# A change to a kernel

A Trainium2 kernel in raw Bass. Each change is traced through the code before it is run; then its result is given, and at the end why.

## The inputs

From the reference program:

~~~python
kernel_name = 'mk_decoder_postln_d2_seqx_r4_39d455'
~~~

The reference program's inputs, by name, type and shape:

~~~text
x: float32 [8, 256, 256]
ctx_768: float32 [8, 77, 192]
L0_attn_W_in: float32 [1024, 256]
L0_attn_conv_w: float32 [512, 4]
L0_attn_conv_b: float32 [512]
L0_attn_W_xproj: float32 [544, 512]
L0_attn_D: float32 [512]
L0_attn_W_out: float32 [256, 512]
L0_xattn_Wq: float32 [256, 1024]
L0_xattn_Wk: float32 [192, 1024]
L0_xattn_Wv: float32 [192, 1024]
L0_xattn_Wo: float32 [1024, 256]
L0_xattn_bo: float32 [256]
L0_ffn_w12: float32 [8, 512, 256]
L0_ffn_w3: float32 [8, 256, 256]
L0_ffn_shared_w1: float32 [1024, 256]
L0_ffn_shared_w2: float32 [1024, 256]
L0_ffn_shared_w3: float32 [256, 1024]
L0_ffn_router_w: float32 [8, 256]
L0_ffn_expert_bias: float32 [8]
L1_attn_w_qkv: float32 [768, 256]
L1_attn_w_out: float32 [256, 256]
L1_attn_b_out: float32 [256]
L1_xattn_Wq: float32 [256, 1024]
L1_xattn_Wk: float32 [192, 1024]
L1_xattn_Wv: float32 [192, 1024]
L1_xattn_Wo: float32 [1024, 256]
L1_xattn_bo: float32 [256]
L1_ffn_g_info: float32 [12, 2, 256]
L1_ffn_W_qkv: float32 [256, 768]
L1_ffn_W_proj: float32 [256, 256]
L1_ffn_b_proj: float32 [256]
~~~

## The kernel

This version passes the check below. Parts that the changes do not touch are left out, as marked.

~~~python
from contextlib import ExitStack
from itertools import chain
import numpy as np
import concourse.bass as bass
from concourse import mybir
F32 = mybir.dt.float32
F32R = mybir.dt.float32r
BF16 = mybir.dt.bfloat16
F16 = mybir.dt.float16
LIFT = float(10 * np.log(2.0))
ALU = mybir.AluOpType
ACT = mybir.ActivationFunctionType
AX = mybir.AxisListType
RMAX = bass.bass_isa.ReduceOp.max
P = 128
B, S, D, CK, CD = 8, 256, 256, 77, 192
H = 16
NE = 8
REG = 5
BIG = float(2.0 ** 100)
EPS = 1e-5
A = slice(None)
# ... lines 23 to 35 left out
    at, out = 0, {}
# ... lines 37 to 42 left out
P1, N1 = places(LAY1)
P1F, N1F = places(LAY1F)
PR, NR = places(LAYR)
PC, NC_ = places(LAYC)
class Signal:
    def __init__(self, sem, steps):
        self.sem, self.n = sem, 0
        self.value = {s: k + 1 for k, s in enumerate(steps)}
    def at(self, *step):
        return self.sem, self.value[step]
    def up(self, *step):
        self.n += 1
        assert self.value[step] == self.n, (step, self.n)
        return self.sem
class Stream:
    pass
def part(t, pl, name, c=None):
    a, n = pl[name]
    v = t[:, a:a + n]
    return v if c is None else v.rearrange("p (c n) -> p c n", c=c)
def pair_of(t, pl, name, c):
    return part(t[0], pl, name, c), part(t[1], pl, name, c)
def cols(t, *idx):
    return tuple(v[idx] for v in t)
def mm3(pe, o, l, r, start, stop):
    pe.matmul(o, l[0], r[0], start=start, stop=False)
    pe.matmul(o, l[0], r[1], start=False, stop=False)
    return pe.matmul(o, l[1], r[0], start=False, stop=stop)
def pause(n):
    for _ in range(n):
        yield
# ... lines 74 to 80 left out
    for _ in chain(first, second):
# ... lines 82 to 92 left out
    for _ in beside(gens):
        pass
def program(nc, x_in, ctx_in, w0_in, w0f_in, wu_in, wr_in, w1_in, w1f_in, const_in, out, keep):
    es = ExitStack()
    with es:
        def sb(name, n, dt=F32, scope=es):
            return scope.enter_context(nc.sbuf_tensor(name, [P, n], dt))
        def sem(name):
            return es.enter_context(nc.semaphore(name))
# ... lines 102 to 116 left out
        for i in range(2):
# ... lines 118 to 120 left out
            st.ps = es.enter_context(nc.psum_tensor(f"ps{i}", [P, 2048], F32))
# ... lines 122 to 128 left out
        def bank(st, i, n=512):
            return st.ps[:, 512 * i:512 * i + n]
        def pair(st, i):
            return st.ps[:, 1024 * i:1024 * (i + 1)]
# ... lines 133 to 139 left out
        w1, w1_raw = weights("w1", N1, phw)
        w1f = sb("w1f", N1F, F32, phw)
# ... lines 142 to 164 left out
        LN = ["add", "bs0", "bs1", "ba", "ln"]
        W0 = ("win", "wxp", "wout", "wq", "wo")
        w0_hi = Signal(sem("w0_hi"), [(n,) for n in W0])
        w0_lo_v = Signal(sem("w0_lo_v"), [("win",)])
        w0_lo_p = Signal(sem("w0_lo_p"), [(n,) for n in W0[1:]])
        ctx_pad = Signal(sem("ctx_pad"), [("pad",)])
        rw = {e: Signal(sem(f"rw_{e}"), [("rw",)]) for e in ("hi", "lo")}
        unit = {e: Signal(sem(f"unit_{e}"), [(n,) for n in range(NU)]) for e in ("hi", "lo")}
        W1A = [*range(0, N1, 960), "wp"]
        w1s = {e: Signal(sem(f"w1_{e}"), [(a,) for a in W1A]) for e in ("hi", "lo")}
        gsum = Signal(sem("guide"), [("sq",), ("gg",)])
        pick = Signal(sem("choose"), [(k,) for k in range(12)])
        pick_all = Signal(sem("choose_all"), [("max",)])
        CONV = [f"cv{k}{c}" for k in (3, 2, 1, 0) for c in range(4)]
        G4 = range(4)
# ... lines 180 to 195 stand in the diff
            for b in batches:
# ... lines 197 to 208 stand in the diff
            for t in MOE:
                if prev is not None:
# ... lines 211 to 214 left out
        def moe_dve(i):
            o = [(b, "xT") for b in streams[i].batches]
# ... lines 217 to 227 left out
        for st in streams:
            i, bs = st.i, st.batches
            st.l0_pe = Signal(sem(f"l0_pe{i}"), steps(["xT", "xb", "z", "proj", "bc", "y"], bs))
            st.l0_act = Signal(sem(f"l0_act{i}"), steps(["xT", "xb", "z", "xc", "xr", "B", "abs", "exp", "ln", "y"], bs))
# ... lines 232 to 234 left out
            for L in range(2):
# ... lines 236 to 238 left out
                st.x_pool[L] = Signal(sem(f"x{L}_pool{i}"), [(b, s) for b in bs for s in xpool(L, b)])
            st.moe_pe = Signal(sem(f"moe_pe{i}"), [(b, "xT") for b in bs] + moe_pe())
            st.gate_pe = Signal(sem(f"gate_pe{i}"), [(b, "sc") for b in bs])
            st.moe_act = Signal(sem(f"moe_act{i}"), [(b, "xT") for b in bs] + [(*t, s) for t in MOE for s in ("silu", "hi")])
            st.gate_act = Signal(sem(f"gate_act{i}"), [(b, "th") for b in bs])
            st.moe_dve = Signal(sem(f"moe_dve{i}"), moe_dve(i))
            st.moe_pool = Signal(sem(f"moe_pool{i}"), [(*t, "lo") for t in MOE])
            st.n_dve = Signal(sem(f"n_dve{i}"), steps(["bs0", "bs1", "ba", "ln"], bs))
            st.n_pool = Signal(sem(f"n_pool{i}"), steps(["ve", "rs"], bs))
            st.a_pe = Signal(sem(f"a_pe{i}"), steps(A1PE, bs))
            st.a_act = Signal(sem(f"a_act{i}"), steps(A1ACT, bs))
            st.a_dve = Signal(sem(f"a_dve{i}"), steps(A1DVE, bs))
            st.a_pool = Signal(sem(f"a_pool{i}"), steps(["z0", "z", "bias", "ve", "rs"], bs))
            st.q_pe = Signal(sem(f"q_pe{i}"), steps(["xT", "qkv"], bs))
            st.q_act = Signal(sem(f"q_act{i}"), steps(["xT", "c0", "c1", "c2"], bs))
# ... lines 254 to 261 stand in the diff
            a = 0 if phase == 4 else 3072
            return tuple(st.r[phase][:, a + 512 * i:a + 512 * (i + 1)].rearrange("p (k n) -> p k n", k=2) for i in range(2))
        def k2(v):
            return v.rearrange("p (k n) -> p k n", k=2)
# ... lines 266 to 312 left out
        def f_views(st, b):
            v = Stream()
            m, r, n = st.m[4], st.r[4], b // 2 % 2
            attn_views(v, st, m, r, 6144, 9216)
            v.vas = [m[:, a:a + 1024].rearrange("p (k h n) -> p k h n", k=2, h=16) for a in (4096, 5120)]
            v.va = v.vas[n]
            v.rawf = m[:, 10752:12288]
            v.raw = k2(v.rawf)
            v.qs = m[0:8, 12288:12800].rearrange("p (h n) -> p h n", h=16)
            v.qx, v.qx2, v.nx, v.ox_ = (m[:, a:a + 128].rearrange("p (c n) -> p c n", c=4) for a in (12800, 12928, 13056, 13184))
            v.px = m[:, 13312:13568].rearrange("p (a n) -> p a n", a=4)
            v.xo = m[:, 13568:13632].rearrange("p (a n) -> p a n", a=4)
            v.os = m[0:8, 13632:13888].rearrange("p (h n) -> p h n", h=16)
            v.rx = m[:, 13888:13892]
            return v
        sim, gg, pos = small[:, 0:16], small[:, 16:32], small[:, 32:48]
# ... lines 329 to 332 left out
        wao, wfq, wfp = pair_of(w1, P1, "wqkv", 2), pair_of(w1, P1, "fqkv", 2), pair_of(wp, {"p": (0, 512)}, "p", 2)
        def ln_room(st, room=None):
# ... lines 335 to 359 left out
        def _(sp):
# ... lines 361 to 410 left out
        def _(pe):
            def tp(o, i, n=128):
                return pe.transpose(o, i, ident[0:n, 0:n])
            def values(st, b, L, o, i):
                v = x_views(st, L)
                for k, (w_, a) in enumerate(v.vw):
                    m = pe.matmul(o[0:CK, :], ctxT[:, a + b * CP:a + b * CP + CK], w_[:, i * 512:(i + 1) * 512], start=k == 0, stop=k == 1)
                m.then_inc(st.x_pe[L].up(b, f"v{i}"), 1)
# ... lines 419 to 430 left out
            def l0(st, b):
# ... lines 432 to 437 left out
                xT = xT_of(st, 1)
# ... lines 439 to 482 left out
                for j in range(2):
                    for k in range(4):
                        m = mm3(pe, bank(st, 3)[:, j * 256:(j + 1) * 256], cols(v.yr, A, k, slice(j * 128, (j + 1) * 128)), cols(v.wout, A, k), k == 0, k == 3)
                m.then_inc(sig.up(b, "y"), 1)
            def xattn(st, b, L):
                v, sig, act_, dve_ = x_views(st, L), st.x_pe[L], st.x_act[L], st.x_dve[L]
                mix_dve = st.a_dve if L else st.l0_dve
                xT = xT_of(st, 3 if L else 1)
# ... lines 491 to 497 stand in the diff
                    pe.wait_ge(*mix_dve.at(b, "add"))
                    keys(st, b, L, bank(st, 1), 1)
# ... lines 500 to 505 left out
                pe.wait_ge(*dve_.at(b, "xT"))
# ... lines 507 to 625 left out
            def gating(st):
                for g, b in enumerate(st.batches):
# ... lines 628 to 635 left out
                    m.then_inc(st.gate_pe.up(b, "sc"), 1)
# ... lines 637 to 640 left out
            def qkv(st, b, w, sig, dve_):
                xT = xT_of(st, 3)
                pe.wait_ge(*dve_.at(b, "xT"))
                for j in range(2):
                    for k in range(2):
                        mm3(pe, bank(st, 2 + j), cols(xT, A, k, slice(j * 128, (j + 1) * 128)), cols(w, A, k, slice(0, 512)), k == 0, k == 1)
                for j in range(2):
# ... lines 648 to 670 stand in the diff
                m.then_inc(sig.up(b, "t2"), 1)
# ... lines 672 to 678 stand in the diff
                            r = 32 * a
                            m = pe.matmul(bank(st, a)[:, 256 * k:256 * k + 256], v.kT[r:r + 32, c, 128 * k:128 * k + 128], v.qT[r:r + 32, c, :], start=True, stop=True)
                    m.then_inc(sig.up(b, f"s{c}"), 1)
                    yield
                    pe.wait_ge(*act_.at(b, f"e{c}"))
                    for k in range(2):
                        for a in range(4):
                            m = pe.matmul(bank(st, c)[32 * a:32 * a + 32, 0:256], v.va[:, k, 4 * c + a, :], w[:, a, k, :], start=k == 0, stop=k == 1)
                    m.then_inc(sig.up(b, f"o{c}"), 1)
            def turn_out(st, b, v, sig):
                for c in range(4):
# ... lines 690 to 705 stand in the diff
                v, sig, act_, dve_ = a_views(st), st.a_pe, st.a_act, st.a_dve
                pe.wait_ge(*st.n_dve.at(b, "ln"))
                turn_x(st, b, sig)
                yield
                if b >= 2:
# ... lines 711 to 721 stand in the diff
                turn_maxima(st, b, v, sig)
                yield
                yield from attend(st, b, v, sig, act_, dve_)
                yield
                pe.wait_ge(*dve_.at(b, "ot3"))
# ... lines 727 to 733 stand in the diff
                turn_x(st, b, st.q_pe)
                yield
                qkv(st, b, wfq, st.q_pe, st.q_dve)
                yield
            def second(st):
                for b in st.batches:
                    yield from a1(st, b)
# ... lines 741 to 744 left out
                    yield
            together([second(st) for st in streams])
# ... lines 747 to 765 stand in the diff
                        r = 32 * a
                        m = pe.matmul(bank(st, a)[32 * c:32 * c + 32, 0:256], v.qx[r:r + 32, c, :], v.kT[r:r + 32, c, :], start=True, stop=True)
                m.then_inc(sig.up(b, "xm"), 1)
                yield
                pe.wait_ge(*dve_.at(b, "nx"))
                tp(bank(st, 0)[:, 0:128], v.nx.rearrange("p c n -> p (c n)")).then_inc(sig.up(b, "x2"), 1)
                yield
                pe.wait_ge(*dve_.at(b, "x2"))
# ... lines 774 to 778 left out
                m.then_inc(sig.up(b, "xs"), 1)
                yield
# ... lines 781 to 802 stand in the diff
                    yield
            together([fa_all(st) for st in streams])
        @block.scalar
        def _(act):
            def copy(o, i):
                return act.activation(o, i, ACT.Copy)
            def turned_x(st, b, hi, pe_, sig):
                act.wait_ge(*pe_.at(b, "xT"))
                copy(hi, k2(bank(st, 0))).then_inc(sig.up(b, "xT"), 1)
            def split0(name):
                a, n = P0[name]
                act.wait_ge(d_w0[name], 16)
                copy(w0[0][:, a:a + n], w0_raw[:, a:a + n]).then_inc(w0_hi.up(name), 1)
# ... lines 816 to 957 left out
            def attend(st, b, v, sig, pe_):
                for c in range(4):
                    yield
                    act.wait_ge(*pe_.at(b, f"s{c}"))
                    act.activation(v.P, st.ps[:, :], ACT.Exp, scale=0.25).then_inc(sig.up(b, f"e{c}"), 1)
            def turned_heads(st, b, o, i, sig, pe_, step):
                act.wait_ge(*pe_.at(b, "t" + step[1:]))
                copy(o.rearrange("p c n -> p (c n)"), pair(st, i)).then_inc(sig.up(b, step), 1)
            def project_out(st, b, v, sig, pe_):
                act.wait_ge(*pe_.at(b, "oT"))
                copy(v.oT[0], k2(bank(st, 2))).then_inc(sig.up(b, "oT"), 1)
            def a1(st, b):
# ... lines 970 to 987 left out
            def fq(st, b):
# ... lines 989 to 994 left out
                for j in range(2):
                    copy(qkv[:, j, 0:512], bank(st, 2 + j)).then_inc(sig.up(b, f"c{j}"), 1)
                copy(qkv[:, :, 512:768], k2(bank(st, 1))).then_inc(sig.up(b, "c2"), 1)
                yield
            def second(st):
                for b in st.batches:
                    yield from a1(st, b)
# ... lines 1002 to 1006 left out
            together([second(st) for st in streams])
# ... lines 1008 to 1028 stand in the diff
                    yield
            together([fa_all(st) for st in streams])
        @block.vector
        def _(dve):
            def tt(o, a, b_, op):
                return dve.tensor_tensor(o, a, b_, op)
            def ts(o, a, s1, s2, op0, op1=None):
                if op1 is None:
                    return dve.tensor_scalar(o, a, s1, None, op0)
                return dve.tensor_scalar(o, a, s1, s2, op0, op1)
            def stt(o, a, s, b_, op0, op1):
                return dve.scalar_tensor_tensor(out=o, in0=a, scalar=s, in1=b_, op0=op0, op1=op1)
            def reduce(o, i, op, **kw):
                return dve.tensor_reduce(o, i, AX.X, op, **kw)
# ... lines 1043 to 1045 left out
            def layernorm(st, b, sig, pool_, ps=None, room=None):
                xb = xb_of(b)
                s6, mv, rs = ln_room(st, room)
                if ps is not None:
                    tt(xb, ps, xb, ALU.add).then_inc(sig.up(b, "add"), 1)
                    yield
                    dve.wait_ge(*sig.at(b, "add"))
                for j in range(2):
                    dve.bn_stats(s6[:, j, :], xb[:, j, :]).then_inc(sig.up(b, f"bs{j}"), 1)
                for j in range(2):
                    yield
                    dve.wait_ge(*sig.at(b, f"bs{j}"))
                    g = dve.bn_aggr(mv[:, j, :], s6[:, j, :])
                g.then_inc(sig.up(b, "ba"), 1)
                yield
                dve.wait_ge(*pool_.at(b, "rs"))
                for j in range(2):
                    n = ts(xb[:, j, :], xb[:, j, :], mv[:, j, 0:1], rs[:, j:j + 1], ALU.subtract, ALU.mult)
                n.then_inc(sig.up(b, "ln"), 1)
            def l0(st, b):
# ... lines 1066 to 1091 left out
                def values(i):
                    dve.wait_ge(*xpe.at(b, f"v{i}"))
                    dve.tensor_copy(xv.V[:, 512 * i:512 * i + 512], bank(st, 1)[0:CK, :]).then_inc(xsig.up(b, f"v{i}"), 1)
# ... lines 1095 to 1125 left out
            def xattn(st, b, L):
# ... lines 1127 to 1130 left out
                def shift(u):
                    dve.wait_ge(*pe_.at(b, f"s{u}"))
                    src = pair(st, u % 2).rearrange("p (a n) -> p a n", a=2)[:, :, 0:308].rearrange("p a (h n) -> p a h n", h=4)
                    mx = v.mx[u].rearrange("p (a h) -> p a h", a=2)
                    reduce(mx, src, ALU.max).then_inc(sig.up(b, f"m{u}"), 1)
                    dve.wait_ge(*sig.at(b, f"m{u}"))
                    tt(v.Pf[u].rearrange("p (a h n) -> p a h n", a=2, h=4), src, mx.unsqueeze(3).to_broadcast([P, 2, 4, CK]), ALU.subtract).then_inc(sig.up(b, f"u{u}"), 1)
                def sums(u):
                    dve.wait_ge(*act_.at(b, f"e{u}"))
                    reduce(v.rc[u], v.Pf[u].rearrange("p (h n) -> p h n", h=8), ALU.add).then_inc(sig.up(b, f"n{u}"), 1)
                    dve.wait_ge(*sig.at(b, f"n{u}"))
                    dve.reciprocal(v.rc[u], v.rc[u]).then_inc(sig.up(b, f"r{u}"), 1)
                shift(0)
# ... lines 1144 to 1151 stand in the diff
                sums(3)
                yield
                for g in G4:
                    yield
                    dve.wait_ge(*act_.at(b, f"o{g}"))
                    tt(v.OT[1][:, 2 * g:2 * g + 2], k2(bank(st, 2 + g % 2)), v.OT[0][:, 2 * g:2 * g + 2].bitcast(F32), ALU.subtract).then_inc(sig.up(b, f"o{g}"), 1)
                    yield
                dve.wait_ge(*pe_.at(b, "y"))
                dve.wait_ge(*st.x_pool[L].at(b, "bias"))
# ... lines 1161 to 1182 left out
            def down(st, turn):
# ... lines 1184 to 1191 left out
                for t in range(4):
                    tile = 4 * half + t
                    xs, y = x[:, tile, :], pair(st, pr)[:, 256 * t:256 * (t + 1)]
# ... lines 1195 to 1211 left out
            def gating(st):
                sm, sig = st.sm, st.moe_dve
                sc, v, cmp1, cmp2, rank = sm[:, 32:48], sm[:, 48:64], sm[:, 80:208], sm[:, 208:336], sm[:, 336:352]
                rb = part(wr, PR, "rb")
                for b in st.batches:
# ... lines 1217 to 1235 left out
                    reduce(rank, cmp1.rearrange("p (a f) -> p a f", f=8), ALU.add).then_inc(sig.up(b, "rk"), 1)
                    dve.wait_ge(*sig.at(b, "rk"))
                    stt(gates[:, 16 * b:16 * b + 16], rank, 2.0, sc, ALU.is_lt, ALU.mult).then_inc(sig.up(b, "gate"), 1)
                    yield
            together([*[moe(st) for st in streams], *[gating(st) for st in streams]])
            def norm_only(st, b):
                yield from layernorm(st, b, st.n_dve, st.n_pool, room=n_room(st))
                yield
            for st in streams:
                dve.wait_ge(*st.moe_dve.at(NU - 1, 1, "acc"))
            together([norm_only(st, st.batches[0]) for st in streams])
            last_moe(dve)
            dve.wait_ge(d_w1f, 16)
            gvec = part(w1f, P1F, "g")
            tt(gsq, gvec, gvec, ALU.mult).then_inc(gsum.up("sq"), 1)
# ... lines 1251 to 1263 stand in the diff
            def out_of(st, b, v, sig, pe_, c):
                dve.wait_ge(*pe_.at(b, f"o{c}"))
                dve.tensor_copy(v.OT[:, c, :], bank(st, c)[:, 0:256]).then_inc(sig.up(b, f"ot{c}"), 1)
            def divide(st, b, v, sig, pe_):
                dve.wait_ge(*pe_.at(b, "t3"))
                src = pair(st, 0).rearrange("p (j h n) -> p j h n", j=2, h=16)
# ... lines 1270 to 1283 stand in the diff
                yield
                dve.wait_ge(*pe_.at(b, "qkv"))
                dve.wait_ge(*st.a_pool.at(b, "z"))
                qk = pair(st, 1).rearrange("p (j h n) -> p j h n", j=2, h=32)
                tt(v.t1, qk, ropec.unsqueeze(2).to_broadcast([P, 2, 32, 16]), ALU.mult).then_inc(sig.up(b, "c"), 1)
                for j in range(2):
                    yield
                    if j:
                        dve.wait_ge(*sig.at(b, "t0"))
                    tt(v.t2[:, :, 0:8], qk[:, j, :, 8:16], ropes[:, j, 0:8].unsqueeze(1).to_broadcast([P, 32, 8]), ALU.mult)
                    tt(v.t2[:, :, 8:16], qk[:, j, :, 0:8], ropes[:, j, 8:16].unsqueeze(1).to_broadcast([P, 32, 8]), ALU.mult).then_inc(sig.up(b, f"a{j}"), 1)
# ... lines 1295 to 1300 stand in the diff
                yield from norm_only(st, b + 2) if b + 2 < B else pause(4)
                yield
# ... lines 1303 to 1306 left out
                divide(st, b, v, sig, pe_)
                yield
                yield from project_out(st, b, v, sig, pe_, act_, st.a_pool, st.a_pool.at(b, "bias"))
            def fq(st, b):
                sig, pe_, act_, m = st.q_dve, st.q_pe, st.q_act, st.m[3]
                qkv, sq, qg = k2(m[:, 2560:4096]), k2(m[:, 7168:7680]), k2(m[:, 7680:8192])
                qq, dq = k2(st.sm[:, 32:64]), k2(st.sm[:, 64:96])
# ... lines 1314 to 1317 left out
                tt(sq, qv, qv, ALU.mult).then_inc(sig.up(b, "sq"), 1)
                tt(qg, qv, gvec.unsqueeze(1).to_broadcast([P, 2, 256]), ALU.mult).then_inc(sig.up(b, "qg"), 1)
                yield
                dve.wait_ge(*sig.at(b, "qg"))
                reduce(qq, sq.rearrange("p j (h n) -> p j h n", h=16), ALU.add)
                reduce(dq, qg.rearrange("p j (h n) -> p j h n", h=16), ALU.add).then_inc(sig.up(b, "dq"), 1)
                yield
                dve.wait_ge(*sig.at(b, "dq"))
# ... lines 1326 to 1336 stand in the diff
                    yield from a1(st, b)
                    yield
# ... lines 1339 to 1344 left out
            ts(sim, sim, 1.0 / 16.0, None, ALU.mult).then_inc(pick.up(0), 1)
            dve.wait_ge(*pick.at(0))
            tt(tmp16, sim, vm, ALU.mult).then_inc(pick.up(1), 1)
            dve.wait_ge(*pick.at(1))
            stt(tmpb, vmi, -BIG, tmp16, ALU.mult, ALU.add)
            stt(tmp16, vmi, BIG, tmp16, ALU.mult, ALU.add).then_inc(pick.up(2), 1)
# ... lines 1351 to 1361 left out
            tt(pos, pos, vm, ALU.mult).then_inc(pick.up(7), 1)
# ... lines 1363 to 1365 left out
            tt(tmpb, pos, vmi, ALU.add).then_inc(pick.up(8), 1)
            dve.wait_ge(*pick.at(8))
            ts(qf[:, :, 0], tmpb, -BIG, None, ALU.mult).then_inc(pick.up(9), 1)
            ts(qf[:, :, 1], tmpb, BIG, -BIG, ALU.mult, ALU.add).then_inc(pick.up(10), 1)
# ... lines 1370 to 1372 left out
            def front(st, b):
                v, sig, pe_ = f_views(st, b), st.f_dve, st.f_pe
                vraw = v.raw[:, :, 512:768].rearrange("p j (h n) -> p j h n", h=16)
# ... lines 1376 to 1382 stand in the diff
                yield
                dve.wait_ge(*pick.at(11))
                for j in range(2):
                    dve.tensor_copy(v.QK[:, j, 0:16, 20:22], qf[:, 2 * b + j, :].unsqueeze(1).to_broadcast([P, 16, 2]))
                    t = dve.tensor_copy(v.QK[:, j, 16:32, 20:22], kf[:, 2 * b + j, :].unsqueeze(1).to_broadcast([P, 16, 2]))
# ... lines 1388 to 1390 left out
                dve.tensor_copy(v.qs, v.QK[0:8, 0, 0:16, :]).then_inc(sig.up(b, "qx"), 1)
                dve.wait_ge(*sig.at(b, "qx"))
                dve.tensor_copy(v.qs[:, :, 20:22], qxf[0:8, 2 * b, :].unsqueeze(1).to_broadcast([8, 16, 2])).then_inc(sig.up(b, "xq"), 1)
                yield
            def fa(st, b):
# ... lines 1396 to 1400 left out
                dve.wait_ge(*pe_.at(b, "xm"))
                reduce(v.nx[:, :, 16], st.ps[:, :].rearrange("p (a n) -> p a n", a=4)[:, :, 0:256], ALU.max, negate=True).then_inc(sig.up(b, "nx0"), 1)
                yield
                dve.wait_ge(*sig.at(b, "nx0"))
                dve.tensor_copy(v.nx[:, :, 17:20], v.nx[:, :, 16:17].to_broadcast([P, 4, 3])).then_inc(sig.up(b, "nx"), 1)
                yield
                dve.wait_ge(*pe_.at(b, "x2"))
                tt(v.qx2, bank(st, 0)[:, 0:128].rearrange("p (c n) -> p c n", c=4), v.qx, ALU.add).then_inc(sig.up(b, "x2"), 1)
                yield
                yield from maxima_of(st, b, v, sig, pe_)
                yield
                nxt = front(st, b + 2) if b + 2 < B else iter(())
                for c in range(4):
                    next(nxt, None)
# ... lines 1415 to 1443 stand in the diff
                    yield
            together([fa_all(st) for st in streams])
        @block.gpsimd
        def _(pool):
# ... lines 1448 to 1451 left out
            def add_bias(st, b, bias, pe_, sig):
                pool.wait_ge(*pe_.at(b, "xT"))
                for j in range(2):
                    t = pool.tensor_tensor(x[:, 2 * b + j, :], x[:, 2 * b + j, :], bias, ALU.add)
                t.then_inc(sig.up(b, "bias"), 1)
            def layernorm(st, b, dve_, sig, room=None):
                s6, mv, rs = ln_room(st, room)
                yield
                pool.wait_ge(*dve_.at(b, "ba"))
                pool.tensor_scalar(rs, mv[:, :, 1], EPS, None, ALU.add).then_inc(sig.up(b, "ve"), 1)
                yield
                pool.wait_ge(*sig.at(b, "ve"))
                pool.tensor_tensor(rs, rs, mhalf[:, 0:2], ALU.pow).then_inc(sig.up(b, "rs"), 1)
                yield
# ... lines 1466 to 1521 left out
            def weights1():
                yield
                yield
                for a in range(0, N1, 960):
                    pool.wait_ge(*w1s["hi"].at(a))
                    pool.tensor_tensor(w1[1][:, a:a + 960], w1_raw[:, a:a + 960], w1[0][:, a:a + 960].bitcast(F32), ALU.subtract).then_inc(w1s["lo"].up(a), 1)
# ... lines 1528 to 1533 left out
            def norm_only(st, b):
                yield from layernorm(st, b, st.n_dve, st.n_pool, n_room(st))
                yield
            together([norm_only(st, st.batches[0]) for st in streams])
            last_moe(pool)
            pool.wait_ge(d_w1f, 16)
# ... lines 1540 to 1545 stand in the diff
                pool.memset(v.QK[:, :, :, 16:32], 0.0)
                pool.memset(v.va[:, :, :, 17:32], 0.0)
                pool.memset(v.va[:, :, :, 16:17], 1.0).then_inc(sig.up(b, "z0"), 1)
                yield
                pool.wait_ge(*sig.at(b, "z0"))
# ... lines 1551 to 1565 stand in the diff
                yield
                pool.wait_ge(*st.q_dve.at(b, "gq"))
                pool.tensor_tensor(qq, qq, k2(mhalf), ALU.pow).then_inc(sig.up(b, "pow"), 1)
                yield
            def second(st):
                for b in st.batches:
                    yield from a1(st, b)
# ... lines 1573 to 1618 left out
def kernel(**inputs):
# ... lines 1620 to 1639 left out
    up = np.concatenate([w12, s12], 0).transpose(2, 0, 1, 3).reshape(P, NU, 1024)
# ... lines 1641 to 1643 left out
    w1 = np.concatenate([rows(a["L1_attn_w_qkv"].T), rows(a["L1_attn_w_out"].T), rows(a["L1_xattn_Wq"]), rows(a["L1_xattn_Wo"]),
                         rows(a["L1_ffn_W_qkv"]), rows(a["L1_ffn_W_proj"])], 1)
    w1f = np.concatenate([kv(a["L1_xattn_Wk"], a["L1_xattn_Wv"]), all_rows(a["L1_attn_b_out"]), all_rows(a["L1_xattn_bo"]),
# ... lines 1647 to 1662 left out
~~~

## The check

Each version is built for the chip and then run in the instruction-level simulator with its race detector on. The run must end, and the outputs must be finite and agree with the reference within bounds. A version can fail by a data race, a semaphore race, a deadlock, NaN or inf, wrong values, a read of memory that it has not written, or a refusal by the build. The simulator fills memory that was never written with NaN and refuses most reads of bytes that still belong to an earlier tile. The race detector takes semaphore waits and drains, with what follows from them, as order. Queue order serves between TensorE's matmuls and transposes, except in the row-tile case below; on another engine it does not order a compute instruction's write after an earlier compute instruction's read, whatever the distance. It also counts as data races, when nothing orders them, two engines on one PSUM bank and 32-partition quadrant, reads included; two matmuls from different row tiles of one tiling mode into one bank and quadrant; and two Pool instructions in which different Q7 cores both read or both write the same 16 partitions, the cores being counted from each operand's start partition. A wait on an engine's compute instruction covers its earlier compute instructions. Most reads of SBUF or PSUM bytes last written under another tensor's name are refused, padding included.

## Change 1, to the kernel above

~~~diff
--- before.py
+++ after.py
@@ -180,16 +180,16 @@
         XPE = ["v0", "v1", "k0", "k1", "xT", "q0", "q1", "s0", "s1", "s2", "s3", "t0", "t1", "o0", "t2", "o1", "t3", "o2", "o3", "y"]
         KV = ["v0", "v1", "k0", "k1"]
         XACT = ["xT", "q0", "q1", "e0", "e1", "e2", "e3", "t0", "t1", "o0", "t2", "o1", "t3", "o2", "o3"]
-        XDVE = ["xT", "m0", "u0", "m1", "u1", "n0", "r0", "m2", "u2", "n1", "r1", "m3", "u3", "n2", "r2", "n3", "r3", "o0", "o1", "o2", "o3", *LN]
+        XDVE = ["xT", "m0", "u0", "m1", "u1", "n0", "r0", "n1", "r1", "m2", "u2", "m3", "u3", "n2", "r2", "n3", "r3", "o0", "o1", "o2", "o3", *LN]
         def xpool(L, b):
             return [*(["kz"] if L or b < 2 else []), "bias", "p0", "p1", "p2", "p3", "ve", "rs"]
         def steps(names, batches, *head):
             return [(*head, b, s) for b in batches for s in names]
-        MX, EXP = [f"mx{c}" for c in G4], [f"e{c}" for c in G4]
+        MX, NM, EXP = [f"mx{c}{j}" for c in G4 for j in range(2)], [f"nm{c}{j}" for c in G4 for j in range(2)], [f"e{c}" for c in G4]
         SPE = [f"{w}{c}" for c in G4 for w in "so"]
         A1PE = ["xT", "qkv", "tk", "tq", *MX, "t2", *SPE, "t3", "oT", "y"]
         A1ACT = ["xT", "va", "Tk", "Tq", *EXP, "oT"]
-        A1DVE = ["xT", "c", "a0", "t0", "a1", "t1", *[f"nm{c}" for c in G4], "T2", *[f"ot{c}" for c in G4], "rc", "on", "oT", *LN]
+        A1DVE = ["xT", "c", "a0", "t0", "a1", "t1", *NM, "T2", *[f"ot{c}" for c in G4], "rc", "on", "oT", *LN]
         FFRONT = ["q", "v", "f", "qx", "xq"]
         def ffn_dve(batches):
             o = []
@@ -197,12 +197,28 @@
                 nxt = [(b + 2, s) for s in FFRONT] if b + 2 < B else [None] * 5
                 if b < 2:
                     o += [(b, s) for s in FFRONT]
-                o += [(b, s) for s in ("nx0", "nx", "x2", "nm0", "nm1", "nm2", "nm3", "T2")]
+                o += [(b, s) for s in ("nx0", "nx", "x2", *NM, "T2")]
                 o += [nxt[0], (b, "ot0"), nxt[1], (b, "ot1"), nxt[2], (b, "ot2"), nxt[3], nxt[4]]
-                o += [(b, s) for s in ("ot3", "xo", "rc", "on", "xr", "xn", "xc", "ov", "oh", "oT", *LN)]
+                o += [(b, s) for s in ("ot3", "xr", "xn", "xc", "rc", "on", "ov", "oT", *LN)]
             return [s for s in o if s is not None]
-        FPE = ["tk", "tq", "xt", "xm", "x2", "xs", *MX, "t2", *SPE, "xo", "t3", "oT", "y"]
-        FACT = ["Tk", "Tq", "xe", "ex", *EXP, "oT"]
+        def ffn_pe(batches):
+            o = []
+            for b in batches:
+                if b < 2:
+                    o += [(b, s) for s in ("tqa", "tk", "tq", "xt")]
+                o += [(b, s) for s in ("xm", "x2", "xs", *MX, "t2", "xo", *SPE, "x3", "t3")]
+                nxt = [(b + 2, s) for s in ("tqa", "tk", "tq", "xt")] if b + 2 < B else []
+                o += [*nxt[0:1], (b, "oT"), *nxt[1:2], (b, "y"), *nxt[2:]]
+            return o
+        def ffn_act(batches):
+            o = []
+            for b in batches:
+                if b < 2:
+                    o += [(b, s) for s in ("Tqa", "Tk", "Tq", "xe")]
+                o += [(b, s) for s in ("ex", "xo", *EXP)]
+                nxt = [(b + 2, s) for s in ("Tqa", "Tk", "Tq", "xe")] if b + 2 < B else []
+                o += [*nxt[0:1], (b, "oT"), *nxt[1:]]
+            return o
         MOE = [(n, k) for n in range(NU) for k in range(2)]
         def moe_pe():
             o, prev = [], None
@@ -254,8 +270,8 @@
             st.q_dve = Signal(sem(f"q_dve{i}"), steps(["xT", "sq", "qg", "dq", "gq", "sc", "sim"], bs))
             st.q_pool = Signal(sem(f"q_pool{i}"), steps(["bias", "pow"], bs))
             st.nm_pool = Signal(sem(f"nm_pool{i}"), [("zero",)])
-            st.f_pe = Signal(sem(f"f_pe{i}"), steps(FPE, bs))
-            st.f_act = Signal(sem(f"f_act{i}"), steps(FACT, bs))
+            st.f_pe = Signal(sem(f"f_pe{i}"), ffn_pe(bs))
+            st.f_act = Signal(sem(f"f_act{i}"), ffn_act(bs))
             st.f_dve = Signal(sem(f"f_dve{i}"), ffn_dve(bs))
             st.f_pool = Signal(sem(f"f_pool{i}"), [("z",), ("clean",), *steps(["ve", "rs"], bs)])
         def xT_of(st, phase):
@@ -491,7 +507,6 @@
                 if not L:
                     pe.wait_ge(*w0_lo_p.at("wo"))
                 if L:
-                    values(st, b, L, bank(st, 0), 0)
                     values(st, b, L, bank(st, 2), 1)
                     keys(st, b, L, bank(st, 3), 0)
                     yield
@@ -648,23 +663,22 @@
                     for k in range(2):
                         m = mm3(pe, bank(st, 1)[:, j * 256:(j + 1) * 256], cols(xT, A, k, slice(j * 128, (j + 1) * 128)), cols(w, A, k, slice(512, 768)), k == 0, k == 1)
                 m.then_inc(sig.up(b, "qkv"), 1)
-            def turn_heads(st, o, v, h0, step):
+            def turn_heads(o, v, h0, cs, js):
+                for c in cs:
+                    for j in js:
+                        m = tp(o[:, c * 256 + j * 128:c * 256 + (j + 1) * 128], v.QK[:, j, h0 + 4 * c:h0 + 4 * c + 4, :].rearrange("p h n -> p (h n)"))
+                return m
+            def maxima_of(st, b, v, sig, dve_):
                 for c in range(4):
                     for j in range(2):
-                        m = tp(o[:, c * 256 + j * 128:c * 256 + (j + 1) * 128], v.QK[:, j, h0 + 4 * c:h0 + 4 * c + 4, :].rearrange("p h n -> p (h n)"))
-                m.then_inc(step, 1)
-            def maxima_of(st, b, v, sig, dve_):
-                for c in range(4):
-                    yield
-                    if c:
-                        pe.wait_ge(*dve_.at(b, f"nm{c - 1}"))
-                    for j in range(2):
+                        if c:
+                            pe.wait_ge(*dve_.at(b, f"nm{c - 1}{j}"))
                         for a in range(4):
                             r = 32 * a
                             m = pe.matmul(bank(st, a)[:, 256 * j:256 * j + 256], v.qT[r:r + 32, c, 128 * j:128 * j + 128], v.kT[r:r + 32, c, :], start=True, stop=True)
-                    m.then_inc(sig.up(b, f"mx{c}"), 1)
-                    yield
-                pe.wait_ge(*dve_.at(b, "nm3"))
+                        m.then_inc(sig.up(b, f"mx{c}{j}"), 1)
+                        yield
+                pe.wait_ge(*dve_.at(b, "nm31"))
             def turn_maxima(st, b, v, sig):
                 for j in range(2):
                     m = tp(bank(st, 1)[:, 128 * j:128 * j + 128], v.NM[:, j, :, :].rearrange("p a n -> p (a n)"))
@@ -672,7 +686,8 @@
             def attend(st, b, v, sig, act_, dve_):
                 w = v.P.rearrange("p (a k n) -> p a k n", a=4, k=2)
                 for c in range(4):
-                    yield
+                    if c:
+                        yield
                     pe.wait_ge(*dve_.at(b, f"ot{c - 1}" if c else "T2"))
                     for k in range(2):
                         for a in range(4):
@@ -690,16 +705,16 @@
                     for j in range(2):
                         m = tp(bank(st, j)[:, 128 * c:128 * c + 128], v.OT[:, c, 128 * j:128 * j + 128])
                 m.then_inc(sig.up(b, "t3"), 1)
-            def project_out(st, b, v, w, sig, dve_):
+            def turn_o(st, b, v, sig):
                 for c in range(2):
                     for j in range(2):
                         m = tp(bank(st, 2)[:, c * 256 + j * 128:c * 256 + (j + 1) * 128], v.o[:, j, c * 128:(c + 1) * 128])
                 m.then_inc(sig.up(b, "oT"), 1)
-                yield
+            def project_out(st, b, v, w, sig, dve_, o):
                 pe.wait_ge(*dve_.at(b, "oT"))
                 for j in range(2):
                     for c in range(2):
-                        m = mm3(pe, bank(st, 1)[:, j * 256:(j + 1) * 256], cols(v.oT, A, c, slice(j * 128, (j + 1) * 128)), cols(w, A, c), c == 0, c == 1)
+                        m = mm3(pe, o[:, j * 256:(j + 1) * 256], cols(v.oT, A, c, slice(j * 128, (j + 1) * 128)), cols(w, A, c), c == 0, c == 1)
                 m.then_inc(sig.up(b, "y"), 1)
                 yield
             def a1(st, b):
@@ -711,11 +726,16 @@
                     pe.wait_ge(*st.q_act.at(b - 2, "c2"))
                 qkv(st, b, wao, sig, dve_)
                 yield
-                pe.wait_ge(*dve_.at(b, "t1"))
+                pe.wait_ge(*dve_.at(b, "t0"))
                 pe.wait_ge(*st.a_pool.at(b, "z"))
                 pe.wait_ge(*act_.at(b, "va"))
-                turn_heads(st, pair(st, 0), v, 16, sig.up(b, "tk"))
-                turn_heads(st, pair(st, 1), v, 0, sig.up(b, "tq"))
+                turn_heads(pair(st, 0), v, 16, G4, [0])
+                turn_heads(pair(st, 1), v, 0, [0, 1], [0])
+                yield
+                pe.wait_ge(*dve_.at(b, "t1"))
+                turn_heads(pair(st, 0), v, 16, G4, [1]).then_inc(sig.up(b, "tk"), 1)
+                turn_heads(pair(st, 1), v, 0, [0, 1], [1])
+                turn_heads(pair(st, 1), v, 0, [2, 3], [0, 1]).then_inc(sig.up(b, "tq"), 1)
                 yield
                 pe.wait_ge(*act_.at(b, "Tq"))
                 yield from maxima_of(st, b, v, sig, dve_)
@@ -727,7 +747,11 @@
                 turn_out(st, b, v, sig)
                 yield
                 pe.wait_ge(*dve_.at(b, "on"))
-                yield from project_out(st, b, v, pair_of(w1, P1, "wao", 2), sig, dve_)
+                turn_o(st, b, v, sig)
+                yield
+                values(st, b, 1, bank(st, 0), 0)
+                yield
+                yield from project_out(st, b, v, pair_of(w1, P1, "wao", 2), sig, dve_, bank(st, 1))
                 yield
             def fq(st, b):
                 pe.wait_ge(*st.x_dve[1].at(b, "ln"))
@@ -747,19 +771,12 @@
             last_q(pe)
             def fa(st, b):
                 v, sig, act_, dve_ = f_views(st, b), st.f_pe, st.f_act, st.f_dve
+                if b < 2:
+                    for _ in early(st, b):
+                        pass
+                yield
                 if b >= 2:
                     pe.wait_ge(*dve_.at(b - 2, "add"))
-                pe.wait_ge(*st.f_pool.at("clean"))
-                pe.wait_ge(*dve_.at(b, "f"))
-                turn_heads(st, pair(st, 0), v, 16, sig.up(b, "tk"))
-                turn_heads(st, pair(st, 1), v, 0, sig.up(b, "tq"))
-                yield
-                pe.wait_ge(*act_.at(b, "Tk"))
-                pe.wait_ge(*dve_.at(b, "xq"))
-                for c in range(4):
-                    m = tp(bank(st, 0)[:, 32 * c:32 * c + 8], v.qs[:, 4 * c:4 * c + 4, :].rearrange("p h n -> p (h n)"), 8)
-                m.then_inc(sig.up(b, "xt"), 1)
-                yield
                 pe.wait_ge(*act_.at(b, "xe"))
                 for c in range(4):
                     for a in range(4):
@@ -781,22 +798,47 @@
                 pe.wait_ge(*act_.at(b, "ex"))
                 yield from maxima_of(st, b, v, sig, dve_)
                 turn_maxima(st, b, v, sig)
-                yield
-                yield from attend(st, b, v, sig, act_, dve_)
-                pe.wait_ge(*act_.at(b, "e3"))
                 for c in range(4):
                     for k in range(2):
                         for a in range(4):
                             m = pe.matmul(bank(st, 0)[32 * a:32 * a + 32, 8 * c:8 * c + 8], v.va[:, k, 4 * c + a, :], v.px[:, a, 32 * k + 8 * c:32 * k + 8 * c + 8], start=k == 0, stop=k == 1)
                 m.then_inc(sig.up(b, "xo"), 1)
                 yield
-                pe.wait_ge(*dve_.at(b, "xo"))
-                tp(bank(st, 2)[:, 0:128], v.ox_.rearrange("p c n -> p (c n)"))
+                pe.wait_ge(*act_.at(b, "xo"))
+                yield from attend(st, b, v, sig, act_, dve_)
+                tp(bank(st, 2)[:, 0:128], v.ox_.rearrange("p c n -> p (c n)")).then_inc(sig.up(b, "x3"), 1)
+                yield
+                pe.wait_ge(*dve_.at(b, "ot3"))
                 turn_out(st, b, v, sig)
                 yield
-                pe.wait_ge(*dve_.at(b, "oh"))
-                yield from project_out(st, b, v, wfp, sig, dve_)
-                yield
+                nxt = early(st, b + 2) if b + 2 < B else iter(())
+                next(nxt, None)
+                yield
+                pe.wait_ge(*dve_.at(b, "ov"))
+                turn_o(st, b, v, sig)
+                yield
+                next(nxt, None)
+                yield
+                yield from project_out(st, b, v, wfp, sig, dve_, bank(st, 2))
+                yield
+                next(nxt, None)
+                yield
+            def early(st, b):
+                v, sig, act_, dve_ = f_views(st, b), st.f_pe, st.f_act, st.f_dve
+                pe.wait_ge(*st.f_pool.at("clean"))
+                pe.wait_ge(*dve_.at(b, "f"))
+                turn_heads(bank(st, 3), v, 0, [0, 1], [0, 1]).then_inc(sig.up(b, "tqa"), 1)
+                yield
+                if b >= 2:
+                    pe.wait_ge(*dve_.at(b - 2, "on"))
+                turn_heads(pair(st, 0), v, 16, G4, [0, 1]).then_inc(sig.up(b, "tk"), 1)
+                yield
+                pe.wait_ge(*act_.at(b, "Tk"))
+                turn_heads(bank(st, 1), v, 8, [0, 1], [0, 1]).then_inc(sig.up(b, "tq"), 1)
+                pe.wait_ge(*dve_.at(b, "xq"))
+                for c in range(4):
+                    m = tp(bank(st, 0)[:, 32 * c:32 * c + 8], v.qs[:, 4 * c:4 * c + 4, :].rearrange("p h n -> p (h n)"), 8)
+                m.then_inc(sig.up(b, "xt"), 1)
             def fa_all(st):
                 for b in st.batches:
                     yield from fa(st, b)
@@ -1008,21 +1050,39 @@
             last_q(act)
             def fa(st, b):
                 v, sig, pe_, dve_ = f_views(st, b), st.f_act, st.f_pe, st.f_dve
+                if b < 2:
+                    for _ in early(st, b):
+                        pass
+                yield
+                act.wait_ge(*pe_.at(b, "xs"))
+                act.activation(v.px, st.ps[:, :].rearrange("p (a n) -> p a n", a=4)[:, :, 0:64], ACT.Exp, scale=0.25).then_inc(sig.up(b, "ex"), 1)
+                yield
+                act.wait_ge(*pe_.at(b, "xo"))
+                copy(v.ox_[:, :, 0:8], bank(st, 0)[:, 0:32].rearrange("p (c n) -> p c n", c=4)).then_inc(sig.up(b, "xo"), 1)
+                yield
+                yield from attend(st, b, v, sig, pe_)
+                nxt = early(st, b + 2) if b + 2 < B else iter(())
+                yield
+                next(nxt, None)
+                yield
+                project_out(st, b, v, sig, pe_)
+                yield
+                next(nxt, None)
+                yield
+                next(nxt, None)
+                yield
+            def early(st, b):
+                v, sig, pe_ = f_views(st, b), st.f_act, st.f_pe
                 act.wait_ge(*st.f_pool.at("clean"))
+                act.wait_ge(*pe_.at(b, "tqa"))
+                copy(v.qT[:, 0:2, :], bank(st, 3).rearrange("p (c n) -> p c n", c=2)).then_inc(sig.up(b, "Tqa"), 1)
+                yield
                 turned_heads(st, b, v.kT, 0, sig, pe_, "Tk")
-                turned_heads(st, b, v.qT, 1, sig, pe_, "Tq")
-                yield
+                yield
+                act.wait_ge(*pe_.at(b, "tq"))
+                copy(v.qT[:, 2:4, :], bank(st, 1).rearrange("p (c n) -> p c n", c=2)).then_inc(sig.up(b, "Tq"), 1)
                 act.wait_ge(*pe_.at(b, "xt"))
                 copy(v.qx[:, :, 0:8], bank(st, 0)[:, 0:128].rearrange("p (c n) -> p c n", c=4)[:, :, 0:8]).then_inc(sig.up(b, "xe"), 1)
-                yield
-                act.wait_ge(*pe_.at(b, "xs"))
-                act.activation(v.px, st.ps[:, :].rearrange("p (a n) -> p a n", a=4)[:, :, 0:64], ACT.Exp, scale=0.25).then_inc(sig.up(b, "ex"), 1)
-                yield
-                yield
-                yield from attend(st, b, v, sig, pe_)
-                yield
-                project_out(st, b, v, sig, pe_)
-                yield
             def fa_all(st):
                 for b in st.batches:
                     yield from fa(st, b)
@@ -1144,8 +1204,8 @@
                 shift(1)
                 yield
                 sums(0)
+                sums(1)
                 shift(2)
-                sums(1)
                 shift(3)
                 yield
                 sums(2)
@@ -1251,13 +1311,13 @@
             dve.wait_ge(*gsum.at("sq"))
             reduce(gg, gsq.rearrange("p (h n) -> p h n", h=16), ALU.add).then_inc(gsum.up("gg"), 1)
             def maxima_of(st, b, v, sig, pe_):
+                dve.wait_ge(*st.nm_pool.at("zero"))
                 for c in range(4):
-                    yield
-                    dve.wait_ge(*st.nm_pool.at("zero"))
-                    dve.wait_ge(*pe_.at(b, f"mx{c}"))
-                    reduce(v.NM[:, :, :, 16 + c].rearrange("p j a -> p a j"), st.ps[:, :].rearrange("p (a j n) -> p a j n", a=4, j=2),
-                           ALU.max, negate=True).then_inc(sig.up(b, f"nm{c}"), 1)
-                    yield
+                    for j in range(2):
+                        dve.wait_ge(*pe_.at(b, f"mx{c}{j}"))
+                        reduce(v.NM[:, j, :, 16 + c], st.ps[:, :].rearrange("p (a j n) -> p a j n", a=4, j=2)[:, :, j, :],
+                               ALU.max, negate=True).then_inc(sig.up(b, f"nm{c}{j}"), 1)
+                        yield
                 dve.wait_ge(*pe_.at(b, "t2"))
                 tt(v.qT, v.qT, bank(st, 1)[:, 0:256].unsqueeze(1).to_broadcast([P, 4, 256]), ALU.add).then_inc(sig.up(b, "T2"), 1)
                 yield
@@ -1270,14 +1330,21 @@
                 dve.reciprocal(v.rc, src[:, :, :, 16]).then_inc(sig.up(b, "rc"), 1)
                 dve.wait_ge(*sig.at(b, "rc"))
                 tt(v.o.rearrange("p j (h n) -> p j h n", h=16), src[:, :, :, 0:16], v.rc.unsqueeze(3).to_broadcast([P, 2, 16, 16]), ALU.mult).then_inc(sig.up(b, "on"), 1)
-            def project_out(st, b, v, sig, pe_, act_, pool_, bias):
+            def project_out(st, b, v, sig, pe_, act_, pool_, bias, o=1):
                 dve.wait_ge(*act_.at(b, "oT"))
                 tt(v.oT[1], k2(bank(st, 2)), v.oT[0].bitcast(F32), ALU.subtract).then_inc(sig.up(b, "oT"), 1)
                 yield
                 dve.wait_ge(*pe_.at(b, "y"))
                 dve.wait_ge(*bias)
-                yield from layernorm(st, b, sig, pool_, k2(bank(st, 1)))
-                yield
+                yield from layernorm(st, b, sig, pool_, k2(bank(st, o)))
+                yield
+            def likeness(st, b):
+                sig, qq, dq = st.q_dve, k2(st.sm[:, 32:64]), k2(st.sm[:, 64:96])
+                dve.wait_ge(*st.q_pool.at(b, "pow"))
+                tt(dq, dq, qq, ALU.mult).then_inc(sig.up(b, "sc"), 1)
+                yield
+                dve.wait_ge(*sig.at(b, "sc"))
+                reduce(sim[:, 2 * b:2 * b + 2], dq, ALU.add).then_inc(sig.up(b, "sim"), 1)
             def a1(st, b):
                 v, sig, pe_, act_ = a_views(st), st.a_dve, st.a_pe, st.a_act
                 turned_x(st, b, xT_of(st, 3), act_, sig)
@@ -1295,6 +1362,8 @@
                     yield
                     dve.wait_ge(*sig.at(b, f"a{j}"))
                     tt(v.QK[:, j, :, 0:16], v.t1[:, j, :, :], v.t2, ALU.add).then_inc(sig.up(b, f"t{j}"), 1)
+                yield
+                yield from likeness(st, b - 2) if b >= 2 else pause(1)
                 yield
                 yield from maxima_of(st, b, v, sig, pe_)
                 yield
@@ -1326,11 +1395,9 @@
                 dve.wait_ge(*gsum.at("gg"))
                 tt(qq, qq, gg.unsqueeze(1).to_broadcast([P, 2, 16]), ALU.mult).then_inc(sig.up(b, "gq"), 1)
                 yield
-                dve.wait_ge(*st.q_pool.at(b, "pow"))
-                tt(dq, dq, qq, ALU.mult).then_inc(sig.up(b, "sc"), 1)
-                yield
-                dve.wait_ge(*sig.at(b, "sc"))
-                reduce(sim[:, 2 * b:2 * b + 2], dq, ALU.add).then_inc(sig.up(b, "sim"), 1)
+                if b + 2 >= B:
+                    for _ in likeness(st, b):
+                        pass
                 yield
             def second(st):
                 for b in st.batches:
@@ -1376,7 +1443,7 @@
                 dve.wait_ge(d_raw[st.i], 16 * (b // 2 + 1))
                 dve.wait_ge(*st.f_pool.at("clean"))
                 if b >= 2:
-                    dve.wait_ge(*pe_.at(b - 2, "tq"))
+                    dve.wait_ge(*pe_.at(b - 2, "xt"))
                 dve.tensor_copy(v.QK[:, :, :, 0:16], v.raw[:, :, 0:512].rearrange("p j (h n) -> p j h n", h=32)).then_inc(sig.up(b, "q"), 1)
                 yield
                 dve.tensor_copy(v.va[:, :, :, 0:16], vraw).then_inc(sig.up(b, "v"), 1)
@@ -1415,29 +1482,22 @@
                     yield
                     out_of(st, b, v, sig, pe_, c)
                     yield
-                dve.wait_ge(*pe_.at(b, "xo"))
-                dve.tensor_copy(v.ox_[:, :, 0:8], bank(st, 0)[:, 0:32].rearrange("p (c n) -> p c n", c=4)).then_inc(sig.up(b, "xo"), 1)
-                yield
-                divide(st, b, v, sig, pe_)
+                dve.wait_ge(*pe_.at(b, "x3"))
                 src = bank(st, 2)[:, 0:128].rearrange("p (a n) -> p a n", a=4)
                 dve.reciprocal(v.rx, src[:, :, 16]).then_inc(sig.up(b, "xr"), 1)
-                yield
                 dve.wait_ge(*sig.at(b, "xr"))
                 tt(v.xo, src[:, :, 0:16], v.rx.unsqueeze(2).to_broadcast([P, 4, 16]), ALU.mult).then_inc(sig.up(b, "xn"), 1)
-                yield
                 dve.wait_ge(*sig.at(b, "xn"))
                 for c in range(4):
-                    t = dve.tensor_copy(v.os[:, 4 * c:4 * c + 4, :], v.xo[32 * c:32 * c + 8, :, :])
+                    t = ts(v.os[:, 4 * c:4 * c + 4, :], v.xo[32 * c:32 * c + 8, :, :], 0.5, None, ALU.mult)
                 t.then_inc(sig.up(b, "xc"), 1)
+                yield
+                divide(st, b, v, sig, pe_)
                 ov = v.o[0:REG, 0, :].rearrange("p (h n) -> p h n", h=16)
-                yield
-                dve.wait_ge(*sig.at(b, "xc"))
-                tt(ov, ov, v.os[0:REG, :, :], ALU.add).then_inc(sig.up(b, "ov"), 1)
-                yield
-                dve.wait_ge(*sig.at(b, "ov"))
-                ts(v.o[0:REG, 0, :], v.o[0:REG, 0, :], 0.5, None, ALU.mult).then_inc(sig.up(b, "oh"), 1)
-                yield
-                yield from project_out(st, b, v, sig, pe_, act_, st.f_pool, st.q_pool.at(b, "bias"))
+                dve.wait_ge(*sig.at(b, "on"))
+                stt(ov, ov, 0.5, v.os[0:REG, :, :], ALU.mult, ALU.add).then_inc(sig.up(b, "ov"), 1)
+                yield
+                yield from project_out(st, b, v, sig, pe_, act_, st.f_pool, st.q_pool.at(b, "bias"), 2)
             def fa_all(st):
                 for b in st.batches:
                     yield from fa(st, b)
@@ -1540,6 +1600,15 @@
             for st in streams:
                 pool.memset(st.sm[:, 128:384], 0.0).then_inc(st.nm_pool.up("zero"), 1)
             def a1(st, b):
+                sig = st.a_pool
+                yield from blank(st, b) if b < 2 else pause(1)
+                yield
+                add_bias(st, b, part(w1f, P1F, "bao"), st.a_pe, sig)
+                yield
+                yield from norm_only(st, b + 2) if b + 2 < B else pause(4)
+                yield from layernorm(st, b, st.a_dve, sig)
+                yield
+            def blank(st, b):
                 v, sig = a_views(st), st.a_pool
                 if b >= 2:
                     pool.wait_ge(*x_done(st, 1, b))
@@ -1551,15 +1620,11 @@
                 for c in range(4):
                     z = pool.memset(v.QK[:, :, 16 + 4 * c:20 + 4 * c, 16 + c:17 + c], 1.0)
                 z.then_inc(sig.up(b, "z"), 1)
-                yield
-                add_bias(st, b, part(w1f, P1F, "bao"), st.a_pe, sig)
-                yield
-                yield from norm_only(st, b + 2) if b + 2 < B else pause(4)
-                yield from layernorm(st, b, st.a_dve, sig)
-                yield
             def fq(st, b):
                 sig = st.q_pool
                 qq = k2(st.sm[:, 32:64])
+                yield
+                yield from blank(st, b + 2) if b + 2 < B else pause(1)
                 yield
                 pool.wait_ge(*st.x_dve[1].at(b, "ln"))
                 add_bias(st, b, part(w1f, P1F, "fb"), st.q_pe, sig)
~~~

### Trace

1. The hunks in order.
 - Step lists: `XDVE` moves n1, r1 ahead of m2; `MX` and a new `NM` become per (c, j), 8 steps each; `ffn_dve` is edited; `FPE`/`FACT` become `ffn_pe`/`ffn_act`.
 - `st.f_pe` and `st.f_act` take the new lists.
 - PE `xattn`, L=1: `values(..., bank(st, 0), 0)` leaves.
 - PE `turn_heads` takes c and j lists; `maxima_of` signals and waits per half j, on banks 0-3.
 - PE `attend`: first yield dropped. `project_out` is split, with `turn_o` (bank 2) and an output bank as argument.
 - PE `a1`: head turns start at t0; `values` now comes after `turn_o` into bank 0.
 - PE `fa`/`early`: turns for b+2 are pulled forward into banks 3, 0-1 and 1; `xo` is read by ACT; a new `x3` is in bank 2.
 - ACT `fa`/`early` match that.
 - DVE `xattn`: sums(1) goes before shift(2).
 - DVE `maxima_of`: eight half reductions. `likeness` is deferred. The order of `fa` changes and 0.5 is folded into `ts`/`stt`.
 - Pool: `blank` is pulled into `fq`.

2. Does every `up` come in list order, so that the assert in `Signal.up` holds? DVE xattn gives m0 u0 m1 u1, then n0 r0 n1 r1, m2 u2 m3 u3, as in `XDVE`. PE fa for b=2 gives xm x2 xs, mx00 to mx31, t2, xo, s0 o0 ... o3, x3, t3, then tqa(4), oT, tk(4), y, tq(4), xt(4). `ffn_pe` lists `nxt[0:1]`, oT, `nxt[1:2]`, y, `nxt[2:]`, the same. ACT gives ex xo e0-e3, Tqa, oT, Tk, Tq, xe, matching. DVE gives xr xn xc, rc on, ov, oT, add..., matching. For b=6 or 7 `nxt` is empty in the lists and `iter(())` in the code. No assert fires here.

3. Early head turns in `a1`. After t0, `turn_heads(pair(st, 1), v, 0, [0, 1], [0])` writes columns 0-127 and 256-383 of pair 1, which is bank 2. Does DVE still read bank 2? `qk` puts j=0 in bank 2 and j=1 in bank 3. The whole-pair read is step c, before a0 and t0; after t0 the two `t2` products read only `qk[:, 1]`, bank 3. Heads c=2,3 land in bank 3 and come after the t1 wait. Bank 1 held the v part, closed by `act_.at(b, "va")`. QK[:, 0] is complete with t0 and z. This split is ordered.

4. `maxima_of`, first trip, PE side. c=0, j=0: four matmuls write `bank(st, a)[:, 0:256]` for a=0..3, and the last one raises mx00. The generator yields, which emits other code but puts no wait on this stream. c=0, j=1: the only wait stands under `if c:`, so none is taken. Four matmuls write `bank(st, a)[:, 256:512]`, all 128 partitions, banks 0-3.

5. The DVE side of the same trip: `dve.wait_ge(*pe_.at(b, "mx00"))`, then `reduce(..., st.ps[:, :].rearrange("p (a j n) -> p a j n", a=4, j=2)[:, :, 0, :], ...)`. This reads columns 0-255 of each of banks 0-3, on all partitions. What orders it against the j=1 matmuls? DVE has waited for mx00 only; PE waits for nothing between mx00 and mx01. The reduction and the four j=1 matmuls are therefore unordered, in the same four banks and all four quadrants. Different columns do not help: the Trainium skill's PSUM page states that two engines colliding on one bank and quadrant raise `PSUM_COLLISION` even at disjoint columns, and that the guard must be by bank × quadrant. The check counts exactly this as a data race.

6. Is there a later wait that orders them anyway? A middle trip, c=1: j=0 waits nm00, then writes columns 0-255 of banks 0-3, while nm01 may be reading columns 256-511 of the same banks. j=1 waits nm01, while nm10 may be reading. At c=3 it is the same. The old loop raised one mx per c after both halves and waited for the whole `nm{c-1}` before touching the banks; that is the order now lost. Possible yields between the halves may insert the other stream's instructions; no printed line makes PE wait for nm00 before the j=1 matmuls. It occurs in a1 and again in fa.

7. The remaining places, briefly. `values` into bank 0 in `a1` follows the `on` wait, and `divide` was the last reader of banks 0-1; x_pe's v0 remains first in its batch. The wait for its weights on PE is not among the printed lines.

8. fa PSUM use. `xo` in bank 0 follows nm31, and ACT's read is closed by `act_.at(b, "xo")` before attend. `x3` in bank 2 follows the e3 wait in `attend` and the ot2 wait before s3. `turn_out` waits ot3. tqa in bank 3 follows ot3; tk in banks 0-1 follows `on`; y in bank 2 follows DVE oT, the last reader of bank 2. tq in bank 1 follows Tk, whose copy read that bank. These are ordered.

9. Values. `v.os` is scaled by 0.5, then `stt(ov, ov, 0.5, v.os)` gives 0.5·o + 0.5·x, as the old add and halving did. `stt` waits on `on`, issued after xc on the same engine and after the xc instruction's position; a wait on an engine's compute instruction covers its earlier compute instructions.

10. `likeness(b-2)` in a1(b) raises sc, sim before q_dve's next xT at fq(b), and the last two batches run it in fq; the order holds. `blank(b+2)` in fq(b) keeps its `x_done` wait and a_pool order (rs of b, then z0 of b+2). Whether its regions meet fq's depends on offsets that are left out.

11. Weighing: steps 2 to 4 show no build assert and no wait cycle in the printed lines. The unordered PE write and DVE read of one bank in the first `maxima_of` of a1 is present on every schedule, since nothing orders it, and comes before the fa phase. The forecast is a data race, as a PSUM bank conflict between the j=1 score matmuls and the j=0 maximum reduction.

Verdict before the run: it fails with a data race (chance of passing: 4 in 100).

### Result

The version failed with a data race.

~~~text
PsumBankConflict: PSUM bank conflict (core 0): PE WRITE(ps0) and the earlier DVE READ(ps0) both use PSUM bank 0, partitions 0-31, and nothing orders them: the earlier instruction is DVE instruction #921 and engine PE is only synchronized with DVE instructions through #920.
Prior Instruction I-14546 : DVE TensorReduce wait:S[a_pe0]>=5 out=[dt.float32@sm0_set+144:[[448, 128], [32, 4]]] in=[dt.float32@ps0_set:[[2048, 128], [512, 4], [1, 256]]] op=AluOpType.max axis=AxisListType.X negate=True  update:S[a_dve0]++1
Current Instruction I-5887 :  PE Matmult out=[dt.float32@ps0_set+256:[[2048, 128], [1, 256]]] in=[dt.float32@m30_set+3072:[[8192, 32], [1, 256]], dt.float32@m30_set+2176:[[8192, 32], [1, 128]]] start_tensor_calc=True stop_tensor_calc=True tile_size=(32, 128) tile_position=(0, 0) 
~~~

## Trying a fix

Step 5 found this: the PE Matmult at `ps0`+256 is the c=0, j=1 score write, and DVE #921, waiting `a_pe0`>=5 (mx00), is the j=0 reduction. Each half must own its banks: a=0,1 then a=2,3, each with both j; this also settles step 6.

~~~diff
--- before.py
+++ after.py
@@ -671,11 +671,12 @@
             def maxima_of(st, b, v, sig, dve_):
                 for c in range(4):
-                    for j in range(2):
+                    for h in range(2):
                         if c:
-                            pe.wait_ge(*dve_.at(b, f"nm{c - 1}{j}"))
-                        for a in range(4):
-                            r = 32 * a
-                            m = pe.matmul(bank(st, a)[:, 256 * j:256 * j + 256], v.qT[r:r + 32, c, 128 * j:128 * j + 128], v.kT[r:r + 32, c, :], start=True, stop=True)
-                        m.then_inc(sig.up(b, f"mx{c}{j}"), 1)
+                            pe.wait_ge(*dve_.at(b, f"nm{c - 1}{h}"))
+                        for j in range(2):
+                            for a in (2 * h, 2 * h + 1):
+                                r = 32 * a
+                                m = pe.matmul(bank(st, a)[:, 256 * j:256 * j + 256], v.qT[r:r + 32, c, 128 * j:128 * j + 128], v.kT[r:r + 32, c, :], start=True, stop=True)
+                        m.then_inc(sig.up(b, f"mx{c}{h}"), 1)
                         yield
                 pe.wait_ge(*dve_.at(b, "nm31"))
@@ -1314,8 +1315,8 @@
                 dve.wait_ge(*st.nm_pool.at("zero"))
                 for c in range(4):
-                    for j in range(2):
-                        dve.wait_ge(*pe_.at(b, f"mx{c}{j}"))
-                        reduce(v.NM[:, j, :, 16 + c], st.ps[:, :].rearrange("p (a j n) -> p a j n", a=4, j=2)[:, :, j, :],
-                               ALU.max, negate=True).then_inc(sig.up(b, f"nm{c}{j}"), 1)
+                    for h in range(2):
+                        dve.wait_ge(*pe_.at(b, f"mx{c}{h}"))
+                        reduce(v.NM[:, :, 2 * h:2 * h + 2, 16 + c].rearrange("p j a -> p a j"), st.ps[:, :].rearrange("p (a j n) -> p a j n", a=4, j=2)[:, 2 * h:2 * h + 2, :, :],
+                               ALU.max, negate=True).then_inc(sig.up(b, f"nm{c}{h}"), 1)
                         yield
                 dve.wait_ge(*pe_.at(b, "t2"))
~~~

Half 0 now uses banks 0 and 1, half 1 banks 2 and 3, on both engines, and each reuse waits for the reduction of those same banks. Row tile a still writes only bank a, and signal counts stay eight per batch. The remaining risk is a later fault hidden so far: the early `values` signal, `blank` in `fq`, or the reordered `fa`, which rest partly on left-out offsets. Chance of passing: 66 in 100.

The patched version passed the check.

The pass confirms that halves divided by bank cure the fault on every trip, in `a1` and `fa`; the patched version was not run on a chip. Eight signals and the overlap of writing one half while the other is reduced remain. Given up is the change's division by `j`: neither half can now be reduced before both its column ranges are written. The printed code shows no further place to mend. The other hunks passed together, and no run tested one alone.

## Why change 1 failed

The check prints the rule that decides the case, and the Trainium skill's PSUM page states it: two engines on one PSUM bank and 32-partition quadrant must be ordered, disjoint columns included. Before the change, one signal per c after both halves, and a wait for the whole reduction before the next c, gave that order.

A chip would be harmed where the two accesses overlap in time: the page reports `PSUM_COLLISION` and mostly wrong reads. No chip run is printed.

The trace in hindsight. The forecast was right. Steps 4 and 5 decided it, and the message confirms the pair they name.

Step 6, on later c, is a further case of the same fault. The message names only c=0; the patched version closes those trips too.

Step 7 left the weight wait for `values` open and step 10 left the offsets of `blank` open. Both rested on left-out lines. The patched version keeps both moves and passes, so for this check those doubts are settled.

To carry over. When a PSUM result is split into column halves with a signal each, check that the write of one half is ordered with the other engine's read of the other half wherever both use one bank and 32-partition quadrant, the first trip included: the producer waits for the reader, or the reader waits for both writes. Otherwise divide the halves by bank or by quadrant.
